# A change to a kernel

A Trainium2 kernel in raw Bass. Each change is traced through the code before it is run; then its result is given, and at the end why.

## The inputs

From the reference program:

~~~python
kernel_name = 'mk_conv_attn_hybrid_d4_conv_nchw1024_r2_6c6211'
~~~

The reference program's inputs, by name, type and shape:

~~~text
x: float32 [1, 512, 32, 32]
L0_conv_log_A: float32 [32]
L0_conv_dt_w: float32 [1, 32]
L0_conv_dt_b: float32 [1]
L0_conv_ln_w: float32 [32, 32]
L0_conv_ln_b: float32 [32, 32]
L1_conv_log_A: float32 [32]
L1_conv_w_dt: float32 [1, 32]
L1_conv_b_dt: float32 [1]
L2_attn_ln_w: float32 [2, 512]
L2_attn_ln_b: float32 [2, 512]
L2_attn_in_proj_w: float32 [2, 2144, 512]
L2_attn_conv_w: float32 [2, 1088, 4]
L2_attn_conv_b: float32 [2, 1088]
L2_attn_dt_bias: float32 [2, 32]
L2_attn_A_log: float32 [2, 32]
L2_attn_D: float32 [2, 32]
L2_attn_rms_w: float32 [2, 1024]
L2_attn_out_proj_w: float32 [2, 512, 1024]
L2_ffn_weight: float32 [512, 512]
L3_attn_norm_w: float32 [512]
L3_attn_in_proj_w: float32 [2308, 512]
L3_attn_in_proj_b: float32 [2308]
L3_attn_A_log: float32 [4]
L3_attn_D: float32 [4]
L3_attn_dt_bias: float32 [4]
L3_attn_out_proj_w: float32 [512, 1024]
L3_attn_out_proj_b: float32 [512]
L3_ffn_gate_w: float32 [8, 512]
L3_ffn_w1: float32 [8, 512, 2048]
L3_ffn_b1: float32 [8, 2048]
L3_ffn_w2: float32 [8, 2048, 512]
L3_ffn_b2: float32 [8, 512]
~~~

## The kernel

This version passes the check below. Parts that the changes do not touch are left out, as marked.

~~~python
from contextlib import ExitStack
import numpy as np
import concourse.bass as bass
from concourse import mybir
P = 128
F32 = mybir.dt.float32
F16 = mybir.dt.float16
U32 = mybir.dt.uint32
ACT = mybir.ActivationFunctionType
ALU = mybir.AluOpType
AX = mybir.AxisListType
ds = bass.ds
SEQ, SIDE = 512, 32
TOK = SIDE * SIDE
TT = TOK // P
# ... lines 16 to 18 left out
DI = 1024
JD = DI // P
NS = 32
# ... lines 22 to 24 left out
E, TOPK = 8, 2
# ... lines 26 to 30 left out
class Core:
    def __init__(self, nc, ctx, ins, out):
        self.nc, self.ctx, self.ins, self.out = nc, ctx, ins, out
# ... lines 34 to 38 left out
        self.tri = self.sb("tri", [P, P])
        self.after = self.sb("after", [P, P])
# ... lines 41 to 49 left out
    def sb(self, name, shape, dt=F32, ctx=None):
        return (ctx or self.ctx).enter_context(self.nc.sbuf_tensor(name, shape, dt))
    def sem(self, name, ctx=None):
        return (ctx or self.ctx).enter_context(self.nc.semaphore(name))
# ... lines 54 to 56 left out
    def load_consts(self, sp):
        for dst, name in ((self.ident, "c_ident"), (self.tri, "c_tri"), (self.after, "c_after"),
                          (self.after16, "c_after16"), (self.tri16, "c_tri16"), (self.ones, "c_ones"), (self.sel16, "c_sel16")):
            sp.dma_start(dst[:], self.ins[name]).then_inc(self.consts_in, 16)
    CONSTS = 7 * 16
    def zero_tables(self, e, zero):
        e.memset(zero[:], 0.0).then_inc(self.zero_set, 1)
        e.wait_ge(self.zero_set, 1)
        e.dma_start(self.xs_dram[0:FILLED * P, :].rearrange("(b p) f -> p b f", p=P),
                    zero[:].unsqueeze(1).to_broadcast([P, FILLED, D])).then_inc(self.zero_out, 16)
        e.dma_start(self.ys_dram[TOPK * TT * P:(FILLED - 2) * P, :].rearrange("(b p) f -> p b f", p=P),
                    zero[:].unsqueeze(1).to_broadcast([P, FILLED - 2 - TOPK * TT, D])).then_inc(self.zero_out, 16)
    def apart(self, e):
        e.sem_inc(self.passed, 1)
class Chain:
    def __init__(self, eng, sem):
        self.eng, self.sem, self.n = eng, sem, 0
# ... lines 74 to 79 left out
def stage_l01(core, ps):
    nc, ins, t = core.nc, core.ins, core.t
    cx = ExitStack()
    sb = lambda n, s, d=F32: core.sb(n, s, d, cx)
    used = []
    sem = lambda n: core.stage_sem("c_" + n, used)
# ... lines 86 to 110 left out
    dec_hi, dec_lo = sb("dec_hi01", [H2, D], F16), sb("dec_lo01", [H2, D], F16)
# ... lines 112 to 147 left out
    def sp(e):
        for j in range(KD):
            e.dma_start(xcm[:, j, :], ins["x_cm"][j * P:(j + 1) * P, :]).then_inc(x_cm_in, 16)
        for dst, name in ((selT, "c_selT"), (g16, "c_g16"), (onesn, "c_onesn"), (lnw, "ln2d_w"), (lnb, "ln2d_b"),
                          (dtw, "dt_w01"), (dtb, "dt_b01"), (loga, "log_A01")):
            e.dma_start(dst[:], ins[name]).then_inc(par_in, 16)
        core.load_consts(e)
        e.dma_start(t[:], ins["x_tm"].rearrange("(i p) f -> p i f", p=P)).then_inc(x_tm_in, 16)
# ... lines 156 to 202 left out
    def per_group(x):
        return x[:].unsqueeze(2).to_broadcast([P, GROUPS, SEQ // GROUPS])
# ... lines 205 to 228 left out
    def act(e):
        own = Chain(e, act_own)
        for k, s in enumerate((rg, rc)):
# ... lines 232 to 283 left out
    def decays(e, l):
# ... lines 285 to 290 left out
        for i in range(TT):
            if i >= 4:
                e.wait_ge(scanned, l * TT + i - 3)
            for m, part in enumerate((dec_hi, dec_lo)):
# ... lines 295 to 299 left out
MB_CX, MB_CB, MB_CC, MB_CDT = DI, 2 * DI, 2 * DI + NS, 2 * DI + 2 * NS
MB_PIECES = 6
MB_ER = 2
MB_EG = 8
MB_HG = H2 // MB_EG
# ... lines 305 to 311 stand in the diff
    nc, ins, t = core.nc, core.ins, core.t
    cx = ExitStack()
    sb = lambda n, s, d=F32: core.sb("mb_" + n, s, d, cx)
    used = []
    sem = lambda n: core.stage_sem("m_" + n, used)
# ... lines 317 to 319 left out
    wi_hi, wi_lo = sb("wi_hi", [P, KD, MB_DPROJ], F16), sb("wi_lo", [P, KD, MB_DPROJ], F16)
    wo_hi, wo_lo = sb("wo_hi", [P, JD, D], F16), sb("wo_lo", [P, JD, D], F16)
# ... lines 322 to 324 left out
    u_hi, u_lo = sb("u_hi", [P, KD, TOK], F16), sb("u_lo", [P, KD, TOK], F16)
# ... lines 326 to 328 left out
    dtx, dtn, dte_ = sb("dtx", [P, TT, H2]), sb("dtn", [P, TT, H2]), sb("dte_", [P, TT, H2])
    dt, la, dend = sb("dt", [P, TT, H2]), sb("la", [P, TT, MB_SPLIT, H2]), sb("dend", [P, TT, H2])
    edec, dte = sb("edec", [P, TT, H2]), sb("dte", [P, TT, H2])
# ... lines 332 to 338 stand in the diff
    uf = M[:].rearrange("p h t -> p (h t)").rearrange("p (i f) -> p i f", i=TT)
    xp, bcp = sb("xp", [P, JD, P + 3]), sb("bcp", [NS, 2, P + 3])
    ca, cbc = sb("ca", [P, JD, P]), sb("cbc", [NS, 2, P])
    th, thbc = sb("th", [P, JD, P]), sb("thbc", [NS, 2, P])
    xc, bcc = sb("xc", [P, JD, P]), sb("bcc", [NS, 2, P])
    thz, sz = th, sb("sz", [P, JD, P])
# ... lines 345 to 349 left out
    ec, yi, dx, y = (quad[:, a, :].rearrange("p (j t) -> p j t", j=JD) for a in range(4))
    ysq = sb("ysq", [P, JD, P])
    y_hi, y_lo = sb("y_hi", [P, JD, P], F16), sb("y_lo", [P, JD, P], F16)
# ... lines 353 to 362 left out
        sem(n) for n in ("dt_mm", "dtn_done", "dt_log", "la_done", "sums_mm", "sums_exp", "cum_ev", "prep"))
# ... lines 364 to 366 left out
    fixed_in, cum_out, pairs_in, ones_set = sem("fixed_in"), sem("cum_out"), sem("pairs_in"), sem("ones_set")
    zeroed = sem("zeroed")
    x_mm, bc_mm, z_mm = sem("x_mm"), sem("bc_mm"), sem("z_mm")
    x_ev, bc_ev = sem("x_ev"), sem("bc_ev")
    halo = sem("halo")
# ... lines 372 to 378 stand in the diff
    intra_mm, ya_done, y_done, yhi_done, ylo_done, ysq_done = (
        sem(n) for n in ("intra_mm", "ya_done", "y_done", "yhi_done", "ylo_done", "ysq_done"))
    rms_mm, rv_done, pow_done, out_mm, h_done = (sem(n) for n in ("rms_mm", "rv_done", "pow_done", "out_mm", "h_done"))
    W_IN = ins["m_in_w"]
    W_OUT = ins["m_out_w"]
# ... lines 384 to 388 left out
    def heads(x):
        return x.rearrange("p (h q) -> p h q", h=H2)
# ... lines 391 to 398 stand in the diff
                if n == 2:
                    e.wait_ge(layer_open, l + 1)
                    e.dma_start(par[:], ins["m_par"][l, :, :]).then_inc(par_in, 16)
# ... lines 402 to 410 left out
            def pair_rows(i):
                e.dma_start(pairs[MB_CR:MB_K, :].rearrange("s (h t) -> s h t", h=H2),
                            cum_rows.rearrange("(s h) t -> s h t", s=MB_SPLIT)[:, :, ds(i * P, P)]).then_inc(pairs_in, 16)
            e.wait_ge(prep, l + 1)
            core.apart(e)
            e.dma_start(cum_rows, cum[0:MB_CR, :]).then_inc(cum_out, 16)
            e.wait_ge(cum_out, l * 16 + 16)
            core.apart(e)
            pair_rows(0)
            with e.Fori(1, TT) as i:
                e.wait_ge(diff, l * (TT * MB_EG) + i * MB_EG)
                core.apart(e)
# ... lines 423 to 425 left out
    def dve(e):
# ... lines 427 to 468 left out
        with e.Fori(0, LAYERS) as l:
            own.n = start + l * OWN_PER_LAYER
            e.wait_ge(layer_open, l + 1)
            core.apart(e)
# ... lines 473 to 480 left out
            core.apart(e)
# ... lines 482 to 488 left out
            own(e.tensor_tensor(dtx[:], ps[:, 2, 0:TT * H2].rearrange("p (i h) -> p i h", i=TT),
                                par[:, MB_DTB:MB_DTB + H2].unsqueeze(1).to_broadcast([P, TT, H2]), ALU.add))
# ... lines 491 to 493 left out
            e.wait_ge(dt_log, l + 1)
            own(e.scalar_tensor_tensor(out=dt[:], in0=dtx[:], scalar=0.0, in1=dte_[:], op0=ALU.max, op1=ALU.add))
# ... lines 496 to 502 stand in the diff
                        for j in range(4 * q, 4 * q + 4):
                            x = e.scalar_tensor_tensor(out=ca[:, j, :], in0=xp[:, j, k:k + P],
                                                       scalar=par[:, MB_CVW + 4 * j + k:MB_CVW + 4 * j + k + 1],
# ... lines 506 to 522 stand in the diff
            def gate(g):
                for q in range(2):
                    e.wait_ge(thz_done, 2 * g + q + 1)
                    e.scalar_tensor_tensor(out=sz[:, 4 * q:4 * q + 4, :], in0=thz[:, 4 * q:4 * q + 4, :], scalar=1.0,
                                           in1=ps[:, 1 - q, :].rearrange("p (j t) -> p j t", j=4),
                                           op0=ALU.add, op1=ALU.mult).then_inc(sz_done, 1)
            def row_norm(g):
                e.wait_ge(rms_mm, g + 1)
                e.tensor_scalar(rv[:], ps[:, 2, 384:385], 1.0 / DI, 4 * MB_EPS, ALU.mult, ALU.add).then_inc(rv_done, 1)
            def add_rows(i, g):
                e.wait_ge(pow_done, g + 1)
                e.wait_ge(out_mm, g + 1)
                e.scalar_tensor_tensor(out=h[:, i, :], in0=ps[:, 7, :], scalar=rs[:], in1=h[:, i, :],
                                       op0=ALU.mult, op1=ALU.add).then_inc(h_done, 1)
            def row_stats(i, g):
                e.wait_ge(h_done, g + 1)
                core.apart(e)
                e.bn_stats(stats[:, i, :], h[:, i, :]).then_inc(stats_done, 1)
# ... lines 541 to 545 left out
            own(e.tensor_tensor(rest[0:MB_CR, :], ps[0:MB_CR, 4:6, :].rearrange("p b n -> p (b n)"), cum[0:MB_CR, :], ALU.subtract))
            e.tensor_copy(cum[H2:2 * H2, :], rest[H2:2 * H2, :])
            own(e.tensor_copy(cum[2 * H2:MB_CR, :], rest[2 * H2:MB_CR, :]))
            e.tensor_tensor(cum[2 * H2:MB_CR, :], rest[2 * H2:MB_CR, :], cum[2 * H2:MB_CR, :], ALU.subtract)
            e.tensor_tensor(dte[:], dend[:], dt[:], ALU.mult).then_inc(prep, 1)
            e.wait_ge(prep, l + 1)
            conv(l * TT)
            gate(l * TT)
# ... lines 554 to 565 stand in the diff
                        e.wait_ge(xtr, g + 1)
                        e.tensor_tensor(heads(xdt[:]), xt, dt[:, i, :].unsqueeze(2).to_broadcast([P, H2, 32]), ALU.mult)
# ... lines 568 to 575 stand in the diff
                    e.tensor_tensor(yi.rearrange("p j t -> p (j t)"), ps[:, 5:7, :].rearrange("p b n -> p (b n)"),
                                    ec.rearrange("p j t -> p (j t)"), ALU.mult).then_inc(yi_done, 1)
                def next_state():
# ... lines 579 to 593 stand in the diff
                e.tensor_tensor(y[:, 4:8, :], ps[:, 2, :].rearrange("p (j t) -> p j t", j=4), yi[:, 4:8, :], ALU.add)\
# ... lines 595 to 600 stand in the diff
            own_before = own.n
            body(0, l * TT, True, False)
            per_chunk = OWN_PER_CONV
# ... lines 604 to 618 left out
            row_norm(l * TT + TT - 1)
            add_rows(TT - 1, l * TT + TT - 1)
            row_stats(TT - 1, l * TT + TT - 1)
            e.wait_ge(stats_done, (l + 1) * TT)
            core.apart(e)
# ... lines 624 to 633 left out
    def act(e):
# ... lines 635 to 647 left out
        with e.Fori(0, LAYERS) as l:
# ... lines 649 to 670 left out
            def decay_sums():
# ... lines 672 to 674 left out
                e.activation(cum[0:MB_CR, :], ps[0:MB_CR, 4:6, :].rearrange("p b n -> p (b n)"), ACT.Copy).then_inc(sums_exp, 1)
            def grow(g):
                e.wait_ge(ecum_mm, g + 1)
                e.activation(ec.rearrange("p j t -> p (j t)"), ps[:, 3:5, :].rearrange("p b n -> p (b n)"), ACT.Exp)\
                    .then_inc(ec_done, 1)
            def project_x(g, is_first):
                if not is_first:
                    e.wait_ge(halo, g)
                    e.wait_ge(xc_done, 2 * g)
                for q in range(2):
                    e.wait_ge(x_mm, 2 * g + q + 1)
                    e.activation(xp[:, 4 * q:4 * q + 4, 3:P + 3], ps[:, q, :].rearrange("p (j t) -> p j t", j=4), ACT.Copy)
                    for j in range(4 * q, 4 * q + 4):
                        w = MB_CVW + 4 * j + TAPS - 1
                        x = e.activation(ca[:, j, :], ps[:, q, (j % 4) * P:(j % 4 + 1) * P], ACT.Identity,
                                         scale=par[:, w:w + 1], bias=par[:, MB_CVB + j:MB_CVB + j + 1])
                    x.then_inc(x_ev, 1)
                e.wait_ge(bc_mm, g + 1)
                e.activation(bcp[:, :, 3:P + 3], ps[0:NS, 0, 0:2 * P].rearrange("p (c t) -> p c t", c=2), ACT.Copy)
                if not is_first:
                    e.wait_ge(bcc_done, g)
                for c in range(2):
                    w = MB_BCW + 4 * c + TAPS - 1
                    x = e.activation(cbc[:, c, :], ps[0:NS, 0, c * P:(c + 1) * P], ACT.Identity,
                                     scale=par[0:NS, w:w + 1], bias=par[0:NS, MB_BCB + c:MB_BCB + c + 1])
# ... lines 700 to 708 stand in the diff
                e.activation(thbc[:], cbc[:], ACT.Tanh).then_inc(tanh, 1)
            def project_z(g):
                e.wait_ge(xc_done, 2 * g + 2)
# ... lines 712 to 721 left out
            project_x(l * TT, True)
            project_z(l * TT)
            def body(i, g, is_first, is_last):
                e.wait_ge(g_mm, g + 1)
                e.activation(btok[:], ps[:, 2, 0:NS], ACT.Copy).then_inc(bt_done, 1)
                for k in range(MB_EG):
                    e.wait_ge(diff, MB_EG * g + k + 1)
                    if k >= MB_ER:
                        e.wait_ge(m_done, MB_EG * g + k - MB_ER + 1)
                    e.activation(E[:, 512 * (k % MB_ER):512 * (k % MB_ER + 1)], ps[:, 3 + k % 2, :], ACT.Exp).then_inc(exped, 1)
                    if not is_first and k == 1:
                        upper_y(g - 1)
                    if not is_first and k == 3:
                        square_y(g - 1)
                if is_last:
                    grow(g)
                else:
                    project_x(g + 1, False)
# ... lines 740 to 743 left out
    def pool(e):
        e.sem_inc(ring_free, 1)
        e.memset(cum[MB_CR:MB_K, :], 1.0).then_inc(ones_set, 1)
# ... lines 747 to 749 left out
        with e.Fori(0, LAYERS) as l:
            e.wait_ge(layer_open, l + 1)
            core.apart(e)
# ... lines 753 to 755 left out
            for i in range(0, TT, 2):
                e.wait_ge(uf_done, l * TT + (i + 1))
                core.apart(e)
                e.tensor_copy(u_hi[:, :, i * P:(i + 1) * P], uf[:, i, :].rearrange("p (k c) -> p k c", k=KD))\
                    .then_inc(uhi_done, 1)
            def conv_bc(g):
                e.wait_ge(bc_ev, g + 1)
                core.apart(e)
                w = par[0:NS, MB_BCW:MB_BCB].rearrange("p (c k) -> p c k", c=2)
                part = [ysq[0:NS, 2 * k + 2:2 * k + 4, :] for k in range(TAPS - 1)]
                for k in range(TAPS - 1):
                    x = e.tensor_tensor(part[k], bcp[:, :, k:k + P], w[:, :, k].unsqueeze(2).to_broadcast([NS, 2, P]), ALU.mult)
                x.then_inc(pool_own, 1)
                e.wait_ge(pool_own, 2 * g + 2)
                core.apart(e)
# ... lines 771 to 773 left out
                core.apart(e)
                e.tensor_tensor(cbc[:], cbc[:], part[0], ALU.add).then_inc(acc_bc, 1)
            def sum_squares(g):
                e.wait_ge(ysq_done, g + 1)
                for k, half in enumerate((4, 2, 1)):
# ... lines 779 to 781 left out
            def keep_halo(g):
                e.wait_ge(acc, 2 * (g + 1))
                e.wait_ge(acc_bc, g + 1)
                core.apart(e)
# ... lines 786 to 793 left out
            def body(i, g, is_first, is_last):
                if not is_first:
                    e.wait_ge(s_done, g)
                    core.apart(e)
                e.tensor_tensor(heads(faded), heads(S[:]), edec[0:NS, i, :].unsqueeze(2).to_broadcast([NS, H2, 32]),
                                ALU.mult).then_inc(smul, 1)
                if not is_first:
                    sum_squares(g - 1)
                e.wait_ge(xc_done, 2 * (g + 1))
                e.tensor_tensor(dx, xc[:], par[:, MB_DCOL:MB_DCOL + JD].unsqueeze(2).to_broadcast([P, JD, P]), ALU.mult)\
                    .then_inc(dx_done, 1)
                if not is_first:
                    power(g - 1)
                if not is_last:
# ... lines 808 to 811 left out
                if is_last:
                    e.wait_ge(s_done, g + 1)
                    core.apart(e)
# ... lines 815 to 820 left out
    def pe(e):
        with e.Fori(0, LAYERS) as l:
# ... lines 823 to 831 left out
            core.apart(e)
            for i in range(TT):
                for k in range(KD):
                    for n, (a, b) in enumerate(((u_hi, wi_hi), (u_hi, wi_lo), (u_lo, wi_hi))):
# ... lines 836 to 855 stand in the diff
            def project_z(i, g):
                e.wait_ge(x_ev, 2 * g + 2)
                project(i, 1, [P * j for j in range(4)], P, z_mm)
                e.wait_ge(bc_ev, g + 1)
                project(i, 0, [P * j for j in range(4, 8)], P, z_mm)
            def out_project(g, first, end):
                e.wait_ge(ylo_done, g + 1)
                for j in range(first, end):
                    for m, (a, b) in enumerate(((y_hi, wo_hi), (y_hi, wo_lo), (y_lo, wo_hi))):
                        x = e.matmul(ps[:, 7, :], a[:, j, :], b[:, j, :], start=(j == 0 and m == 0),
                                     stop=(j == JD - 1 and m == 2))
                if end == JD:
                    x.then_inc(out_mm, 1)
# ... lines 869 to 875 stand in the diff
            e.matmul(ps[:, 3, TT * H2:2 * TT * H2], core.ones[:], la2, start=True, stop=True)
            for i in range(TT):
                x = e.matmul(ps[0:MB_CR, 4 + i // 4, (i % 4) * P:(i % 4 + 1) * P], la[:, i, :, :].rearrange("p s h -> p (s h)"),
                             core.tri[:], start=True, stop=True)
            x.then_inc(sums_mm, 1)
# ... lines 881 to 887 stand in the diff
                if not is_first:
                    e.wait_ge(ya_done, g)
                core.apart(e)
# ... lines 891 to 893 left out
                if not is_first:
                    e.wait_ge(yi_done, g)
                core.apart(e)
                for j in range(JD):
# ... lines 898 to 900 left out
                if not is_first:
                    e.wait_ge(s_done, g)
                core.apart(e)
# ... lines 904 to 921 stand in the diff
                                 start=True, stop=True)
                x.then_inc(ecum_mm, 1)
                e.wait_ge(x_scaled, g + 1)
                for j in range(JD):
# ... lines 926 to 932 left out
                if is_first:
                    e.wait_ge(m_done, MB_EG * (g + 1))
                else:
                    e.wait_ge(h_done, g)
                for hh in range(H2):
                    bank = 7 if hh < 16 else 2
                    c = (hh // 4) % 4
                    x = e.matmul(ps[32 * (hh % 4):32 * (hh % 4) + 32, bank, c * P:(c + 1) * P],
                                 xdt[:, 32 * hh:32 * hh + 32], M[:, hh, :], start=True, stop=True)
                x.then_inc(intra_mm, 1)
                if not is_last:
                    project_z(i + 1, g + 1)
            chunks(e, l, body)
            out_project(l * TT + TT - 1, 0, JD)
# ... lines 947 to 951 left out
FF_RSQ = float(np.float32(1 / np.sqrt(D)))
def stage_ffn(core, ps):
    nc, ins, t = core.nc, core.ins, core.t
    cx = ExitStack()
    sb = lambda n, s, d=F32: core.sb("f_" + n, s, d, cx)
    used = []
    sem = lambda n: core.stage_sem("f_" + n, used)
# ... lines 959 to 961 left out
    ternT = sb("ternT", [P, KD, D], F16)
    had = sb("had", [P, KD, D], F16)
# ... lines 964 to 968 left out
    u_hi, u_lo = sb("u_hi", [P, 2, D], F16), sb("u_lo", [P, 2, D], F16)
    amax, tscale, inv, mult = (sb(n, [P, TT]) for n in ("amax", "tscale", "inv", "mult"))
    minus_magic = sb("minus_magic", [P, 1])
    qa, qc = sb("qa", [P, D]), sb("qc", [P, 2, D])
    qT = sb("qT", [P, 2, D], F16)
# ... lines 974 to 981 left out
        sem(n) for n in ("h_mm", "qa_done", "q_done", "q_tr", "q_ev", "o_mm", "o_done", "t_done"))
# ... lines 983 to 987 left out
    def sp(e):
        e.dma_start(wn[:], ins["f_w"].rearrange("(j p) i -> p j i", p=P)).then_inc(w_in, 16)
        e.dma_start(had[:], ins["c_had"].rearrange("(k p) n -> p k n", p=P)).then_inc(had_in, 16)
# ... lines 991 to 1073 left out
    def pe(e):
# ... lines 1075 to 1090 left out
        def rotate(i):
# ... lines 1092 to 1097 left out
            for k in range(KD):
                for m, a in enumerate((u_hi, u_lo)):
# ... lines 1100 to 1121 left out
AT_HN = 4
# ... lines 1123 to 1127 left out
def stage_l3(core, ps):
    nc, ins, t = core.nc, core.ins, core.t
    cx = ExitStack()
    sb = lambda n, s, d=F32: core.sb("ab_" + n, s, d, cx)
    used = []
    sem = lambda n: core.stage_sem("a_" + n, used)
    wi_hi, wi_lo = sb("wi_hi", [P, KD, AT_DPROJ], F16), sb("wi_lo", [P, KD, AT_DPROJ], F16)
    wo_hi, wo_lo = sb("wo_hi", [P, JD, D], F16), sb("wo_lo", [P, JD, D], F16)
# ... lines 1136 to 1143 left out
    u_hi, u_lo = sb("u_hi", [P, KD, TOK], F16), sb("u_lo", [P, KD, TOK], F16)
    small = lambda n, d=F32: sb(n, [P, TT, AT_HN], d)
    dtx, dtn, dtl, dt, la, dend, ecum, edec, dte = (small(n) for n in "dtx dtn dtl dt la dend ecum edec dte".split())
    la_hi, la_lo = small("la_hi", F16), small("la_lo", F16)
    bc = sb("bc", [P, 2 * AT_HN * NS])
    bct = sb("bct", [NS, 2 * AT_HN, P])
    r_hi, r_lo = sb("r_hi", [P, AT_HN, P], F16), sb("r_lo", [P, AT_HN, P], F16)
    E, gm, M = sb("E", [P, AT_HN, P]), sb("gm", [P, AT_HN, P]), sb("M", [P, AT_HN, P])
    M_hi, M_lo = sb("M_hi", [P, AT_HN, P], F16), sb("M_lo", [P, AT_HN, P], F16)
    xs, xe, dx = (sb(n, [P, DI]) for n in ("xs", "xe", "dx"))
    xs_hi, xs_lo = sb("xs_hi", [P, DI], F16), sb("xs_lo", [P, DI], F16)
    zt, th, sz, y1, y = (sb(n, [P, DI]) for n in ("zt", "th", "sz", "y1", "y"))
    S = sb("S", [NS, DI])
    yT_hi, yT_lo = sb("yT_hi", [P, DI], F16), sb("yT_lo", [P, DI], F16)
# ... lines 1158 to 1169 left out
     intra_mm, xhi_done, xlo_done, xe_done, dx_done, y2_done, y_done, yt_mm, yhi_done, ylo_done, out_mm, t_done) = \
# ... lines 1171 to 1185 left out
    def sp_ahead(e):
        e.dma_start(nw[:], ins["a_nw"]).then_inc(nw_in, 16)
        for n in range(KD):
            e.dma_start(raw[n][:], ins["a_in_w"][n * P:(n + 1) * P, :]).then_inc(raw_in[n], 16)
    def sp(e):
        for dst, name in zip((inb, outb, alog, dpar, dtb), PARS):
            e.dma_start(dst[:], ins[name].partition_broadcast(P)).then_inc(par_in, 16)
# ... lines 1193 to 1201 left out
    def dve(e):
# ... lines 1203 to 1232 left out
        e.tensor_tensor(la[:], dt[:], nega[:].unsqueeze(1).to_broadcast([P, TT, AT_HN]), ALU.mult).then_inc(la_done, 1)
# ... lines 1234 to 1244 left out
        def gate(g):
            e.wait_ge(thz_done, g + 1)
            e.scalar_tensor_tensor(out=sz[:], in0=th[:], scalar=1.0, in1=zt[:], op0=ALU.add, op1=ALU.mult)\
                .then_inc(sz_done, 1)
        def take_x(g):
            e.wait_ge(x_mm, g + 1)
# ... lines 1251 to 1267 left out
        def add_rows(i, g):
            e.wait_ge(out_mm, g + 1)
            e.scalar_tensor_tensor(out=t[:, i, :], in0=ps[:, 0, :], scalar=0.5, in1=t[:, i, :], op0=ALU.mult,
                                   op1=ALU.add).then_inc(t_done, 1)
        def body(i, first, last):
# ... lines 1273 to 1279 left out
            x.then_inc(gm_done, 1)
            e.wait_ge(gm_done, g + 1)
            e.wait_ge(exped, g + 1)
            e.tensor_tensor(M[:], E[:], gm[:], ALU.mult).then_inc(m_done, 1)
            e.wait_ge(mhi_done, g + 1)
            e.tensor_tensor(M_lo[:], M[:], M_hi[:], ALU.subtract).then_inc(mlo_done, 1)
# ... lines 1286 to 1311 left out
            if not last:
                e.wait_ge(diff, g + 1)
# ... lines 1314 to 1342 left out
    def act(e):
# ... lines 1344 to 1384 left out
        def body(i, first, last):
# ... lines 1386 to 1388 left out
            e.wait_ge(diff, g + 1)
            e.activation(E[:], ps[:, 1, :].rearrange("p (h t) -> p h t", h=AT_HN), ACT.Exp).then_inc(exped, 1)
# ... lines 1391 to 1398 left out
            e.wait_ge(m_done, g + 1)
            e.activation(M_hi[:], M[:], ACT.Copy).then_inc(mhi_done, 1)
# ... lines 1401 to 1405 left out
    def pool(e):
# ... lines 1407 to 1410 left out
        e.tensor_tensor(t[:], t[:], outb[:].unsqueeze(1).to_broadcast([P, TT, D]), ALU.add).then_inc(bias_added, 1)
# ... lines 1412 to 1420 left out
    def pe(e):
# ... lines 1422 to 1436 left out
        def project(i, out, col, width):
            for k in range(KD):
                for m, (a, b) in enumerate(((u_hi, wi_hi), (u_hi, wi_lo), (u_lo, wi_hi))):
                    x = e.matmul(out, a[:, k, ds(i * P, P)], b[:, k, col:col + width],
                                 start=(k == 0 and m == 0), stop=(k == KD - 1 and m == 2))
            return x
        def project_bc(i):
            project(i, ps[:, 1, 0:2 * AT_HN * NS], AT_CBC, 2 * AT_HN * NS).then_inc(bc_mm, 1)
# ... lines 1445 to 1448 left out
        def project_x(i):
            project(i, ps[:, 2, :], AT_CX, 512)
            project(i, ps[:, 3, :], AT_CX + 512, 512).then_inc(x_mm, 1)
# ... lines 1452 to 1460 left out
        def out_project(g):
            e.wait_ge(ylo_done, g + 1)
            for j in range(JD):
                for m, (a, b) in enumerate(((yT_hi, wo_hi), (yT_hi, wo_lo), (yT_lo, wo_hi))):
                    x = e.matmul(ps[:, 0, :], a[:, j * P:(j + 1) * P], b[:, j, :], start=(j == 0 and m == 0),
                                 stop=(j == JD - 1 and m == 2))
            x.then_inc(out_mm, 1)
        def body(i, first, last):
# ... lines 1469 to 1481 left out
            x.then_inc(diff, 1)
# ... lines 1483 to 1493 left out
            if not last:
                e.wait_ge(exped, g + 1)
                project_bc(i + 1)
            e.wait_ge(xe_done, g + 1)
            e.wait_ge(gm_done, g + 1)
# ... lines 1499 to 1539 left out
def stage_moe(core, ps):
    nc, ins, t = core.nc, core.ins, core.t
    cx = ExitStack()
    sb = lambda n, s, d=F32: core.sb("eb_" + n, s, d, cx)
    used = []
    sem = lambda n: core.stage_sem("e_" + n, used)
# ... lines 1546 to 1561 left out
    before = sb("before", [P, TT + 1, E])
    nb, cum, first, first_slot = (sb(n, [P, E]) for n in ("nb", "cum", "first", "first_slot"))
# ... lines 1564 to 1608 left out
    def load(e, m, q):
        e.dma_start(raw[q], ins["e_w"][ds(m * P, P), :]).then_inc(raw_in[q], 16)
# ... lines 1611 to 1613 left out
    def sp(e):
        for dst, name in PARS:
            e.dma_start(dst[:], ins[name]).then_inc(par_in, 16)
# ... lines 1617 to 1634 left out
    def dve(e):
# ... lines 1636 to 1716 left out
        def bias(x, s, j):
            e.wait_ge(h_mm, s * EX_FG + (j + 1))
            e.wait_ge(hlo_done, s * EX_FG + (j + 1))
            e.tensor_tensor(hb[:, j % 2, :].rearrange("p (c n) -> p c n", c=EX_GB),
                            ps[:, j, :].rearrange("p (c n) -> p c n", c=EX_GB),
                            b1[:, ds(x, 1), j * EX_GB:(j + 1) * EX_GB].rearrange("p o c -> p (o c)").unsqueeze(2)
                            .to_broadcast([P, EX_GB, P]), ALU.add).then_inc(h_taken, 1)
# ... lines 1724 to 1799 left out
    def pe(e):
# ... lines 1801 to 1818 left out
        e.matmul(ps[:, 7, TT * E:2 * TT * E], core.tri[:], m2, start=True, stop=True)
# ... lines 1820 to 1831 left out
        def turn(s):
            e.wait_ge(xg_in, s * 16 + 16)
            core.apart(e)
# ... lines 1835 to 1839 left out
        def layer1(s, side):
            for j in range(EX_FG):
                e.wait_ge(h_taken, s * EX_FG + (j + 1))
                for c in range(EX_GB):
                    f = j * EX_GB + c
                    for k in range(KD):
                        for m, (a, b) in enumerate(((w_hi, x_hi), (w_hi, x_lo), (w_lo, x_hi))):
# ... lines 1847 to 1849 left out
        def block(s):
            x = e.value_load(plan[0:1, ds(s + PLAN_OWNER, 1)], min_val=0, max_val=E - 1)
            side = e.value_load(plan[0:1, ds(s + PLAN_SIDE, 1)], min_val=0, max_val=1)
# ... lines 1853 to 1860 left out
            for j in range(EX_FG):
# ... lines 1862 to 1864 left out
                for c in range(EX_GB):
                    for m, (a, b) in enumerate(((h_hi, w_hi), (h_hi, w_lo), (h_lo, w_hi))):
                        o = e.matmul(ps[:, 5, :], a[:, j, c * P:(c + 1) * P],
                                     b[:, ds(side, 1), KD + j, c * D:(c + 1) * D].rearrange("p o c -> p (o c)"),
# ... lines 1869 to 1871 left out
    def pool(e):
# ... lines 1873 to 1879 left out
        def fetch(s):
            e.dma_start(xg[:], xs_dram[ds(s * P, P), :]).then_inc(xg_in, 16)
# ... lines 1882 to 1885 left out
        def block(s):
            e.wait_ge(turned, s + 2)
            core.apart(e)
            fetch(s + 2)
            e.wait_ge(y_ev, s + 1 + YEV0)
            core.apart(e)
            e.dma_start(ys_dram[ds(s * P, P), :], y[:]).then_inc(y_out, 16)
# ... lines 1893 to 1900 left out
        core.apart(e)
# ... lines 1902 to 1909 left out
def program(nc, ins, out):
    with ExitStack() as ctx:
        core = Core(nc, ctx, ins, out)
        ps = ctx.enter_context(nc.psum_tensor("banks", [P, 8, 512], F32))
        stages = []
        before = ctx.enter_context(ExitStack())
# ... lines 1916 to 1929 left out
        def _(sp):
            for k, stage in enumerate(stages):
# ... lines 1932 to 1937 left out
        def _(act):
            for k, stage in enumerate(stages):
# ... lines 1940 to 1943 left out
        def _(dve):
            for k, stage in enumerate(stages):
# ... lines 1946 to 1949 left out
        def _(pool):
            for k, stage in enumerate(stages):
# ... lines 1952 to 1959 left out
        def _(pe):
            for k, stage in enumerate(stages):
# ... lines 1962 to 1964 left out
def shape_constants():
    k = np.arange(P)
    c = {"c_ident": np.eye(P, dtype=np.float32),
         "c_tri": (k[:, None] <= k[None, :]).astype(np.float32),
         "c_after": (k[:, None] > k[None, :]).astype(np.float32)}
    c["c_tri16"] = c["c_tri"].astype(np.float16)
    c["c_after16"] = c["c_after"].astype(np.float16)
    c["c_ones"] = np.ones((P, P), np.float32)
    r, j, p = np.arange(H2)[:, None, None], np.arange(JD)[None, :, None], k[None, None, :]
# ... lines 1974 to 1981 stand in the diff
    c["c_onesn"] = np.full((P, P), 1 / (per_group * TOK), np.float32)
    signs = np.ones((1, 1))
    while signs.shape[0] < D:
        signs = np.block([[signs, signs], [signs, -signs]])
    c["c_had"] = signs.astype(np.float16)
    c["c_iota"] = np.tile(np.concatenate([np.arange(E), 1 - 2 * (np.arange(E) % 2), np.arange(MOST)]).astype(np.float32), (P, 1))
    return c
def laid_out(i):
    x = i["x"].reshape(SEQ, TOK)
    columns = lambda a: a.reshape(LAYERS, -1, P).transpose(0, 2, 1)
    par = np.zeros((LAYERS, P, MB_NPAR), np.float32)
# ... lines 1993 to 1995 left out
    par[:, :, MB_CVW:MB_CVB] = conv_w[:, :DI].reshape(LAYERS, JD, P, TAPS).transpose(0, 2, 1, 3).reshape(LAYERS, P, -1)
# ... lines 1997 to 1999 left out
    par[:, :, MB_DCOL:MB_RMSW] = columns(np.repeat(i["L2_attn_D"], DI // H2, axis=1))
# ... lines 2001 to 2005 left out
    return {
        "x_cm": x, "x_tm": x.T,
        "ln2d_w": i["L0_conv_ln_w"].reshape(TT, P).T, "ln2d_b": i["L0_conv_ln_b"].reshape(TT, P).T,
        "dt_w01": np.stack([np.tile(i["L0_conv_dt_w"][0], 4), np.tile(i["L1_conv_w_dt"][0], 4)], 1),
        "dt_b01": np.stack([np.tile(i["L0_conv_dt_b"], SIDE), np.tile(i["L1_conv_b_dt"], SIDE)], 1),
        "log_A01": np.stack([i["L0_conv_log_A"], i["L1_conv_log_A"]], 1),
# ... lines 2012 to 2019 left out
        "e_w": np.concatenate([w1, w2], 1).reshape(-1, EX_F)}
def kernel(**inputs):
    import concourse.bacc as bacc
    from concourse.bass_utils import run_bass_kernel_spmd
    arrays = {**shape_constants(), **laid_out({k: np.asarray(v) for k, v in inputs.items()})}
    arrays = {k: np.ascontiguousarray(v) for k, v in arrays.items()}
    nc = bacc.Bacc("TRN2", target_bir_lowering=False, num_devices=1)
    ins = {k: nc.dram_tensor(k, v.shape, mybir.dt.from_np(v.dtype), kind="ExternalInput").ap() for k, v in arrays.items()}
    out = nc.dram_tensor("out", [TOK, D], F32, kind="ExternalOutput").ap()
    program(nc, ins, out)
    result = run_bass_kernel_spmd(nc, [arrays], core_ids=[0]).results[0]["out"]
    return np.ascontiguousarray(np.asarray(result).T).reshape(1, SEQ, SIDE, SIDE)
~~~

## The check

Each version is built for the chip and then run in the instruction-level simulator with its race detector on. The run must end, and the outputs must be finite and agree with the reference within bounds. A version can fail by a data race, a semaphore race, a deadlock, NaN or inf, wrong values, a read of memory that it has not written, or a refusal by the build. The simulator fills memory that was never written with NaN and refuses most reads of bytes that still belong to an earlier tile. The race detector takes semaphore waits and drains, with what follows from them, as order. Queue order serves between TensorE's matmuls and transposes, except in the row-tile case below; on another engine it does not order a compute instruction's write after an earlier compute instruction's read, whatever the distance. It also counts as data races, when nothing orders them, two engines on one PSUM bank and 32-partition quadrant, reads included; two matmuls from different row tiles of one tiling mode into one bank and quadrant; and two Pool instructions in which different Q7 cores both read or both write the same 16 partitions, the cores being counted from each operand's start partition. A wait on an engine's compute instruction covers its earlier compute instructions. Most reads of SBUF or PSUM bytes last written under another tensor's name are refused, padding included.

## Change 1, to the kernel above

~~~diff
--- before.py
+++ after.py
@@ -305,7 +305,6 @@
 MB_SPLIT = 3
 MB_CR = MB_SPLIT * H2
 MB_K = MB_CR + MB_SPLIT
-MB_NEVER = -60000.0
 MB_LNW, MB_LNB, MB_CVW, MB_CVB, MB_BCW, MB_BCB, MB_DCOL, MB_RMSW, MB_DTB, MB_ALOG = 0, 4, 8, 40, 48, 56, 58, 66, 74, 106
 MB_NPAR = 138
 def stage_mamba(core, ps):
@@ -332,7 +331,6 @@
     cum = sb("cum", [MB_K, TOK], F16)
     pairs = sb("pairs", [MB_K, H2 * P], F16)
     sel = sb("sel", [MB_CR, JD, P], F16)
-    ident16, never = sb("ident16", [P, P], F16), sb("never", [P, P], F16)
     cum_rows = nc.dram_tensor("cum_rows", [MB_CR, TOK], F16).ap()
     E = sb("E", [P, MB_ER * 512])
     M = sb("M", [P, H2, P])
@@ -372,7 +370,7 @@
     acc, tanh, xc_done, bcc_done = sem("acc"), sem("tanh"), sem("xc_done"), sem("bcc_done")
     thz_done, sz_done = sem("thz_done"), sem("sz_done")
     xtr, x_scaled, g_mm, bt_done = (sem(n) for n in ("xtr", "x_scaled", "g_mm", "bt_done"))
-    diff, exped, m_done = sem("diff"), sem("exped"), sem("m_done")
+    diff, exped, m_done, gm_done = sem("diff"), sem("exped"), sem("m_done"), sem("gm_done")
     ecum_mm, ec_done, inter_mm, yi_done, yid_done, dx_done = (
         sem(n) for n in ("ecum_mm", "ec_done", "inter_mm", "yi_done", "yid_done", "dx_done"))
     ds_mm, smul, s_done = sem("ds_mm"), sem("smul"), sem("s_done")
@@ -391,8 +389,7 @@
     def sp(e):
         e.dma_start(kept, t[:]).then_inc(t_kept, 16)
         e.dma_start(pairs[0:MB_CR, :], ins["c_pairs"]).then_inc(fixed_in, 16)
-        for dst, name in ((sel, "c_sel3"), (ident16, "c_ident16"), (never, "c_never")):
-            e.dma_start(dst[:], ins[name]).then_inc(fixed_in, 16)
+        e.dma_start(sel[:], ins["c_sel3"]).then_inc(fixed_in, 16)
         with e.Fori(0, LAYERS) as l:
             e.wait_ge(ring_free, l + 1)
             for n in range(MB_PIECES):
@@ -496,7 +493,7 @@
             e.wait_ge(nega_done, l + 1)
             e.tensor_tensor(la[:], dt[:].unsqueeze(2).to_broadcast([P, TT, MB_SPLIT, H2]),
                             nega[:].unsqueeze(1).unsqueeze(1).to_broadcast([P, TT, MB_SPLIT, H2]), ALU.mult).then_inc(la_done, 1)
-            def conv(g, after_half=None, inside=None, after_x=None):
+            def conv(g, after_taps=None, between=None):
                 for q in range(2):
                     e.wait_ge(x_ev, 2 * g + q + 1)
                     for k in range(TAPS - 1):
@@ -506,17 +503,15 @@
                                                        in1=ca[:, j, :], op0=ALU.mult, op1=ALU.add)
                         if k < TAPS - 2:
                             own(x)
-                        if q == 1 and k == 0 and inside:
-                            inside()
                     x.then_inc(acc, 1)
-                    if q == 0 and after_half:
-                        after_half()
+                if after_taps:
+                    after_taps()
                 for q in range(2):
                     e.wait_ge(tanh, 3 * g + q + 1)
                     e.scalar_tensor_tensor(out=xc[:, 4 * q:4 * q + 4, :], in0=th[:, 4 * q:4 * q + 4, :], scalar=1.0,
                                            in1=ca[:, 4 * q:4 * q + 4, :], op0=ALU.add, op1=ALU.mult).then_inc(xc_done, 1)
-                    if q == 0 and after_x:
-                        after_x()
+                    if q == 0 and between:
+                        between()
                 e.wait_ge(tanh, 3 * g + 3)
                 e.scalar_tensor_tensor(out=bcc[:], in0=thbc[:], scalar=1.0, in1=cbc[:], op0=ALU.add, op1=ALU.mult)\
                     .then_inc(bcc_done, 1)
@@ -554,12 +549,14 @@
             def body(i, g, is_first, is_last):
                 xt = heads(ps[:, 5:7, :].rearrange("p b n -> p (b n)"))
                 e.wait_ge(bt_done, g + 1)
+                e.tensor_tensor(ps[:, 2, 2 * P:3 * P], ps[:, 2, P:2 * P], core.tri[:], ALU.mult).then_inc(gm_done, 1)
+                e.wait_ge(gm_done, g + 1)
                 for k in range(MB_EG):
                     e.wait_ge(exped, g * MB_EG + k + 1)
-                    e.tensor_tensor(M[:, MB_HG * k:MB_HG * (k + 1), :],
-                                    E[:, 512 * (k % MB_ER):512 * (k % MB_ER + 1)].rearrange("p (h t) -> p h t", h=MB_HG),
-                                    ps[:, 2, P:2 * P].unsqueeze(1).to_broadcast([P, MB_HG, P]), ALU.mult)\
-                        .then_inc(m_done, 1)
+                    e.scalar_tensor_tensor(out=M[:, MB_HG * k:MB_HG * (k + 1), :],
+                                           in0=E[:, 512 * (k % MB_ER):512 * (k % MB_ER + 1)].rearrange("p (h t) -> p h t", h=MB_HG),
+                                           scalar=1.0, in1=ps[:, 2, 2 * P:3 * P].unsqueeze(1).to_broadcast([P, MB_HG, P]),
+                                           op0=ALU.min, op1=ALU.mult).then_inc(m_done, 1)
                     if k == 1 and not is_first:
                         lower_y(g - 1)
                     if k == 3:
@@ -568,8 +565,6 @@
                     if k == 5:
                         e.tensor_tensor(heads(xe[:]), xt, dte[:, i, :].unsqueeze(2).to_broadcast([P, H2, 32]), ALU.mult)\
                             .then_inc(x_scaled, 1)
-                if not is_first:
-                    row_norm(g - 1)
                 def from_state():
                     e.wait_ge(inter_mm, g + 1)
                     e.wait_ge(ec_done, g + 1)
@@ -579,15 +574,17 @@
                     e.wait_ge(ds_mm, g + 1)
                     e.wait_ge(smul, g + 1)
                     e.tensor_tensor(S[:], faded, ps[0:NS, 3:5, :].rearrange("p b n -> p (b n)"), ALU.add).then_inc(s_done, 1)
+                def last_rows():
+                    if not is_first:
+                        add_rows(i - 1, g - 1)
+                    from_state()
                 if is_last:
-                    add_rows(i - 1, g - 1)
-                    from_state()
-                    next_state()
+                    row_norm(g - 1)
+                    last_rows()
                 else:
                     e.wait_ge(dx_done, g + 1)
-                    conv(g + 1, None if is_first else lambda: add_rows(i - 1, g - 1), from_state, next_state)
-                if not is_first:
-                    row_stats(i - 1, g - 1)
+                    conv(g + 1, None if is_first else lambda: row_norm(g - 1), last_rows)
+                next_state()
                 e.wait_ge(intra_mm, g + 1)
                 e.wait_ge(yid_done, g + 1)
                 e.tensor_tensor(y[:, 0:4, :], ps[:, 7, :].rearrange("p (j t) -> p j t", j=4), yi[:, 0:4, :], ALU.add)
@@ -595,6 +592,8 @@
                     .then_inc(ya_done, 1)
                 e.wait_ge(ya_done, g + 1)
                 e.tensor_tensor(y, y, sz[:], ALU.mult).then_inc(y_done, 1)
+                if not is_first:
+                    row_stats(i - 1, g - 1)
                 if not is_last:
                     e.wait_ge(y_done, g + 1)
                     gate(g + 1)
@@ -700,9 +699,9 @@
                 x.then_inc(bc_ev, 1)
                 if is_first:
                     decay_sums()
-                else:
-                    grow(g - 1)
                 for q in range(2):
+                    if q == 1 and not is_first:
+                        grow(g - 1)
                     e.wait_ge(acc, 2 * g + q + 1)
                     e.activation(th[:, 4 * q:4 * q + 4, :], ca[:, 4 * q:4 * q + 4, :], ACT.Tanh).then_inc(tanh, 1)
                 e.wait_ge(acc_bc, g + 1)
@@ -836,20 +835,17 @@
                         x = e.matmul(ps[:, 2, i * H2:(i + 1) * H2], a[:, k, i * P:(i + 1) * P], b[:, k, MB_CDT:MB_CDT + H2],
                                      start=(k == 0 and n == 0), stop=(k == KD - 1 and n == 2))
             x.then_inc(dt_mm, 1)
-            def project(i, bank, tiles, width, done):
-                for n, f in enumerate(tiles):
+            def project(i, bank, tiles, width, done, at=0):
+                for n, f in enumerate(tiles, at):
                     for k in range(KD):
                         for m, (a, b) in enumerate(((wi_hi, u_hi), (wi_lo, u_hi), (wi_hi, u_lo))):
                             x = e.matmul(ps[0:width, bank, n * P:(n + 1) * P], a[:, k, f:f + width],
                                          b[:, k, ds(i * P, P)], start=(k == 0 and m == 0), stop=(k == KD - 1 and m == 2))
-                x.then_inc(done, 1)
-            def project_x(i, g, is_first, rows=None):
-                if not is_first:
-                    e.wait_ge(sz_done, 2 * g)
-                for q in range(2):
-                    project(i, q, [MB_CX + P * j for j in range(4 * q, 4 * q + 4)], P, x_mm)
-                    if q == 0 and rows:
-                        rows()
+                if done:
+                    x.then_inc(done, 1)
+            def project_x(i, n):
+                project(i, n // 2, [MB_CX + P * j for j in (2 * n, 2 * n + 1)], P, x_mm if n % 2 else None, n % 2 * 2)
+            def project_bc(i, g):
                 e.wait_ge(x_ev, 2 * g + 1)
                 core.apart(e)
                 project(i, 0, [MB_CB, MB_CC], NS, bc_mm)
@@ -869,7 +865,9 @@
             def sum_rows(g):
                 e.wait_ge(ysum_done, 3 * g + 3)
                 e.matmul(ps[:, 2, 384:385], ysq[:, 0, :], core.ones[:, 0:1], start=True, stop=True).then_inc(rms_mm, 1)
-            project_x(0, l * TT, True)
+            for n in range(4):
+                project_x(0, n)
+            project_bc(0, l * TT)
             e.wait_ge(la_done, l + 1)
             la2 = la[:, :, 0, :]
             e.matmul(ps[:, 3, 0:TT * H2], core.after[:], la2, start=True, stop=True)
@@ -881,7 +879,7 @@
             project_z(0, l * TT)
             e.wait_ge(prep, l + 1)
             e.wait_ge(w_lo, (l + 1) * MB_PIECES)
-            e.wait_ge(fixed_in, 4 * 16)
+            e.wait_ge(fixed_in, 2 * 16)
             e.wait_ge(ones_set, 1)
             def body(i, g, is_first, is_last):
                 e.wait_ge(bcc_done, g + 1)
@@ -904,18 +902,21 @@
                 for k in range(MB_EG):
                     if k >= 2:
                         e.wait_ge(exped, MB_EG * g + k - 1)
-                    e.matmul(ps[:, 3 + k % 2, :], ident16[:], never[:].unsqueeze(1).to_broadcast([P, MB_HG, P]), start=True, stop=False)
-                    e.matmul(ps[:, 3 + k % 2, :], cum[:, ds(i * P, P)], pairs[:, 512 * k:512 * k + 512], start=False, stop=True)\
+                    e.matmul(ps[:, 3 + k % 2, :], cum[:, ds(i * P, P)], pairs[:, 512 * k:512 * k + 512], start=True, stop=True)\
                         .then_inc(diff, 1)
-                    if k >= 4 and not is_first:
-                        out_project(g - 1, 2 * (k - 4), 2 * (k - 3))
-                def last_rows():
+                    if k >= 4 and not is_last:
+                        if k == 4:
+                            e.wait_ge(sz_done, 2 * (g + 1))
+                            core.apart(e)
+                        project_x(i + 1, k - 4)
+                if not is_first:
+                    out_project(g - 1, 0, JD // 2)
+                if not is_last:
+                    project_bc(i + 1, g + 1)
+                if not is_first:
+                    out_project(g - 1, JD // 2, JD)
                     e.wait_ge(m_done, MB_EG * (g + 1))
                     sum_rows(g - 1)
-                if is_last:
-                    last_rows()
-                else:
-                    project_x(i + 1, g + 1, False, None if is_first else last_rows)
                 e.wait_ge(exped, MB_EG * (g + 1))
                 for j in range(JD):
                     x = e.matmul(ps[:, 3 + j // 4, (j % 4) * P:(j % 4 + 1) * P], sel[:, j, :], cum[0:MB_CR, ds(i * P, P)],
@@ -1974,8 +1975,6 @@
     c["c_sel16"] = (r == 4 * j + p // 32).astype(np.float16)
     c["c_sel3"] = np.tile(c["c_sel16"], (MB_SPLIT, 1, 1))
     c["c_pairs"] = np.tile(np.repeat(-np.eye(H2, dtype=np.float16), P, 1), (MB_SPLIT, 1))
-    c["c_ident16"] = np.eye(P, dtype=np.float16)
-    c["c_never"] = (MB_NEVER * c["c_after"]).astype(np.float16)
     c["c_selT"] = (np.arange(H2)[None, None, :] == 4 * j + k[:, None, None] // 32).astype(np.float32)
     per_group = SEQ // GROUPS
     c["c_g16"] = ((k[:, None] // per_group == k[None, :] // per_group) / per_group).astype(np.float32)
~~~

### Trace

1. Hunks in order.
- `MB_NEVER`, `ident16`, `never` and their DMAs go. `fixed_in` gets two increments of 16.
- Semaphore `gm_done` is added.
- `conv` loses its three hooks and gains `after_taps` (after both tap halves) and `between` (after the first `xc` half).
- DVE `body` writes masked scores to `ps[:, 2, 2P:3P]`. The M product becomes `min(E, 1) * gm`.
- `row_norm`, `add_rows`, `from_state`, `next_state` and `row_stats` move.
- ACT `grow` moves between the two tanh halves.
- PE `project` gets `at` and an optional `done`. `project_x` is cut into four pieces and `project_bc` split off.
- PE loses the mask matmul. `project_x` moves into k = 4..7, `out_project` after the loop, in two halves.
- Wait `fixed_in` becomes 32. Two host constants go.

2. Constants. `sp` now issues `pairs` and `sel` on `fixed_in`: 2 × 16 = 32, matching the PE wait. No printed line still names the removed tiles or inputs.

3. Is the mask the same set? `never` was nonzero at `c_after`, partition > column. `c_tri` is partition <= column, its complement. Scores have the source on partitions and time on columns, so multiplying by `core.tri` zeroes the same entries. Kept differences are at most about zero, so `min(E,1)` changes only rounding.

4. Masked entries now have positive differences, and Exp may reach +inf in E. Then `op0=ALU.min` with 1.0 gives 1, and `op1=ALU.mult` with gm = 0 gives 0. The min comes first, so no inf * 0 forms. A NaN would need a non-finite difference; the cum operands are the same fp16 values as before. E has no other printed reader, so an inf dies in M. Whether an intermediate inf alone would be reported is not shown.

5. Operands. The gm product has one PSUM input, `core.tri` in SBUF, and an fp32 PSUM output. The M instruction has E in SBUF and gm in PSUM. The Trainium skill limits VectorE to one PSUM tensor input and 4-byte PSUM writes, and both hold. Read after write is closed by `e.wait_ge(gm_done, g + 1)`; g runs on across layers, one increment each.

6. Is `core.tri` loaded before DVE reads it? PE uses it for the decay sums. DVE reads those through the `sums_exp`/`rest` path and reaches `prep` before body 0. The load is therefore ordered if PE waited for it, which its earlier passing use required; that wait is in left-out lines.

7. Bank 2 users. ACT reads 0:NS and increments `bt_done`, which DVE waits for before writing 256:384. PE next writes bank 2 in `sum_rows` (column 384), after `m_done >= 8(g+1)`; all eight M products have finished. `row_norm(g-1)` waits `rms_mm >= g`. Intra matmuls write bank 2 after `h_done >= g`, and `add_rows(g-1)` follows `row_norm` on DVE behind `pow_done`. At g = 0 the intra path waits `m_done >= 8`. PE then rewrites the bank in the next body after `ya_done`. No pair is open.

8. PE `project_x` pieces: n=0 writes bank 0 columns 0–255 without increment. n=1 starts at 2, writes 256–511 and increments `x_mm`. n=2 and 3 do the same in bank 1. Two increments per chunk match ACT's `2 * g + q + 1`. Tile columns 2n, 2n+1 cover 0..7.

9. Are banks 0 and 1 free at k=4? The wait is `sz_done >= 2(g+1)`. For g=0 that is 2, after `gate(0)`; for g=3 it is 8. This equals the old wait with the argument g+1. Gate waits for `thz_done`, so ACT's reads are done too. ACT reads bank 0 after `x_mm`, while PE is in bank 1. `project_bc(i+1, g+1)` waits `x_ev >= 2(g+1)+1` before it reuses bank 0.

10. Deadlock in a middle chunk, g=2. PE issues the eight diffs with waits up to `exped` 22, and from k=4 on an x piece after each diff. ACT finishes its exponentials, gated by `m_done` from DVE, whose k=1 `lower_y(1)` depends on ACT's upper half at k=1. DVE waits for `exped` 18 at k=1, and ACT increments it before `upper_y`. `out_project(1,...)` waits `ylo_done` 2, given in that pass. ACT enters `project_x(3)` and gives `x_ev` 7; PE runs `project_bc`, giving `bc_mm` 4. `sum_rows(1)` waits `ysum_done` 6 from Pool, fed by `square_y(1)` at ACT's k=3. No wait points to later work.

11. DVE then does both tap halves (`acc` 7, 8) and `row_norm(1)` on `rms_mm` 2. ACT takes `acc` 7, tanh, then `grow(2)` on `ecum_mm` 3. PE reaches that after `sum_rows` and `exped` 24, neither needing the taps. DVE `between` gets `pow_done` 2, `out_mm` 2, `inter_mm` 3, `ec_done` 3. PE's intra wait on `h_done` 2 is served by `add_rows(1)` before `from_state`. The later tanh for bc needs Pool's `acc_bc`; Pool's `power(1)` needs `rv_done` 2, already given. No cycle closes.

12. Does moving `from_state` past the first `xc` write expose readers of old `xc` or `bcc`? Pool's `dx` read is covered by `wait_ge(dx_done, g + 1)`, and PE's transposes by `xtr` at k=3. `bcc` is overwritten at conv's end, after `from_state` waited `inter_mm`. That covers earlier TensorE reads.

13. `next_state` after conv: banks 3 and 4 are reused by PE only after `s_done >= g` in the next body, and Pool also waits `s_done` before fading S. Delay only. `ds_mm` follows `grow`'s read through waits in left-out lines 926–932, which the diff does not alter.

14. Bank 7: `out_project` in two halves accumulates only there; `project_bc` between them writes bank 0, and `start` clears only its own bank. `y_hi`/`y_lo` are rewritten in the next body, after `y_done`, hence after `intra_mm` later on PE.

15. Last chunk: DVE does `row_norm`, `add_rows`, `from_state`, `next_state`; ACT calls `grow(g)`; PE does both halves and `sum_rows` since `not is_first`. First chunk: `after_taps` is None and `add_rows` is skipped, so no count is missing. `row_stats(g-1)` after `y_done` still waits `h_done`, and gives eight per layer with the tail call.

16. The `own` calls inside conv keep their number, so `OWN_PER_CONV` still fits. Both M waits and `gm_done` lie outside that chain.

17. Weighing: no race or cycle appears. The riskiest new access is the DVE write and read of bank 2, closed by `bt_done` before and `m_done >= 8(g+1)` in PE after. The residual doubt is an inf in E, which `ALU.min` absorbs. The forecast is a pass.

Verdict before the run: it passes the check (chance of passing: 82 in 100).

### Result

The version produced NaN or inf.

~~~text
NonfiniteError: dt.float32@banks_set+1536:[[4096, 128], [1, 512]]_acted has 22122 nonfinite elements, 33.7554931640625%
~~~

## Trying a fix

Step 4 saw the inf in `E` and left its reporting open. Offset 1536 is 3 * 512, the start of bank 3, read by `ACT.Exp`; 22122 of its 65536 results, all explicable by masked differences, are nonfinite. `ALU.min` comes too late; the differences need clipping before `ACT.Exp`.

~~~diff
--- before.py
+++ after.py
@@ -372,4 +372,5 @@
     xtr, x_scaled, g_mm, bt_done = (sem(n) for n in ("xtr", "x_scaled", "g_mm", "bt_done"))
     diff, exped, m_done, gm_done = sem("diff"), sem("exped"), sem("m_done"), sem("gm_done")
+    clipped = sem("clipped")
     ecum_mm, ec_done, inter_mm, yi_done, yid_done, dx_done = (
         sem(n) for n in ("ecum_mm", "ec_done", "inter_mm", "yi_done", "yid_done", "dx_done"))
@@ -728,5 +729,8 @@
                     if k >= MB_ER:
                         e.wait_ge(m_done, MB_EG * g + k - MB_ER + 1)
-                    e.activation(E[:, 512 * (k % MB_ER):512 * (k % MB_ER + 1)], ps[:, 3 + k % 2, :], ACT.Exp).then_inc(exped, 1)
+                    part = E[:, 512 * (k % MB_ER):512 * (k % MB_ER + 1)]
+                    e.activation(part, ps[:, 3 + k % 2, :], ACT.Relu, scale=-1.0).then_inc(clipped, 1)
+                    e.wait_ge(clipped, MB_EG * g + k + 1)
+                    e.activation(part, part, ACT.Exp, scale=-1.0).then_inc(exped, 1)
                     if not is_first and k == 1:
                         upper_y(g - 1)
~~~

`ACT.Relu` with scale -1 turns a positive difference into 0 and keeps the size of a negative one, so `ACT.Exp` with scale -1 gives at most 1. The `clipped` count matches `exped`, and its wait orders the read of `E` after the write. The old waits still guard the slot and bank. The risks are one more semaphore and a later fault in the reordered chunk that the early stop hid; neither shows in the printed lines. Chance of passing: 82 in 100.

The patched version passed the check.

The run confirms that no checked result is nonfinite, and that the reordered chunk passes with one more semaphore; the patched version was not run on a chip. The patch cures the overflow at `ACT.Exp` and keeps the mask matmul out. It adds one ACT instruction and one wait per piece, eight of each per chunk. `ALU.min` with 1.0 in the M product is now redundant; its removal was not run.

## Why change 1 failed

The rule comes from the check: it lists "NaN or inf" among the failures without limiting it to the outputs, and the message shows that an intermediate result counts. A clamp in the consumer therefore comes too late.

Before the change the matmul of `ident16` with `never` added -60000 to each masked difference, so exp gave 0 there. By the code, a chip would likely lose nothing from the unclipped version, as the clamp precedes the product (not run). The patch removes an inf that the check refuses; by the code it repairs no wrong value in `M`.

The trace in hindsight. Step 4 found the mechanism, "Exp may reach +inf in E", then closed it with "an inf dies in M" and added "Whether an intermediate inf alone would be reported is not shown". That sentence fits the printed check, but an open question of that kind is a risk to weigh and not one to set aside. The step followed the inf to its consumer and did not stop at the instruction that produces it.

It also did not size the exponent. Its own reasoning made the masked differences positive; whether a sum of decays over up to 127 tokens stays below about 88.7, where fp32 exp overflows, was the question to ask. The `min` with 1.0 was itself a sign that large values were expected.

Step 17 repeated the error by calling the inf a "residual doubt" that `ALU.min` absorbs, and its forecast of a pass rested on that. Step 3's mask complement holds. The patched version keeps the reordered waits of steps 7 to 15 and passes, so the run disputes none of that order.

To carry over. When a mask moves from before an exp to after it, bound the unmasked exponents against fp32 overflow at the exp's own output. A later clamp or zero factor does not help where the check refuses inf on the way.
